# A change to a kernel

A Trainium2 kernel in raw Bass. Each change is traced through the code before it is run; then its result is given, and at the end why.

## The inputs

From the reference program:

~~~python
kernel_name = 'mk_xattn_seq_d1_seqx_r8_836d87'
~~~

The reference program's inputs, by name, type and shape:

~~~text
x: float32 [128, 64, 128]
ctx_1024: float32 [128, 64, 128]
L0_xattn_Wq: float32 [128, 1024]
L0_xattn_Wk: float32 [128, 1024]
L0_xattn_Wv: float32 [128, 1024]
L0_xattn_Wo: float32 [1024, 128]
L0_xattn_bo: float32 [128]
L0_xattn_W1: float32 [128, 512]
L0_xattn_b1: float32 [512]
L0_xattn_W2: float32 [512, 128]
L0_xattn_b2: float32 [128]
~~~

## The kernel

This version passes the check below. Parts that the changes do not touch are left out, as marked.

~~~python
from contextlib import ExitStack
import concourse.bass as bass
from concourse import mybir
FP32 = mybir.dt.float32
FP32R = mybir.dt.float32r
ALU = mybir.AluOpType
ACT = mybir.ActivationFunctionType
AX = mybir.AxisListType
def cross_attention_block(nc, x, context, wq, wk, wv, wo, bo, w1, b1, w2, b2, out):
    sequences, length, dim = x.shape
    inner = wq.shape[1]
    ff = w1.shape[1]
    d_head = 64
    P = 128
    HP = inner // P
    FC = ff // P
# ... lines 17 to 19 left out
    GT = 2 * P
    HALF = HP // 2
# ... lines 22 to 25 left out
    FT = 4 * P
    FSTEPS = tokens // FT
    x_rows = x.rearrange("b l d -> (b l) d").rearrange("(t p) d -> p t d", p=P)
    block_rows = [[src.rearrange("b l d -> (b l) d")[:, 32 * q:32 * q + 32]
                   .rearrange("(t a p) d -> p t a d", a=4, p=32) for q in range(4)] for src in (x, context)]
    out_rows = out.rearrange("b l d -> (b l) d").rearrange("(t p) d -> p t d", p=P)
    with ExitStack() as outer:
        def sb(name, shape, dt=FP32, to=outer):
            return to.enter_context(nc.sbuf_tensor(name, shape, dt))
        def sem(name, to=outer):
# ... lines 36 to 43 stand in the diff
        b1_col, b2_col = sb("b1_col", [P, FC]), sb("b2_col", [P, 1])
        x1 = sb("x1", [P, PAIRS, dim])
# ... lines 46 to 53 stand in the diff
            probs = [sb(f"probs{n}", [P, 2 * HP, length], to=ctx) for n in range(2)]
            blocksT = [sb(f"blocksT{n}", [P, 4, Q, 2, HP], to=ctx) for n in range(2)]
            probsT = [sb(f"probsT{n}", [P, 4, Q, 2, HP], to=ctx) for n in range(2)]
            wq_f, wk_f, wv_f = blocksT[0][:, 0:2], blocksT[0][:, 2:4], blocksT[1][:, 0:2]
            wo_f = blocksT[1][:, 2:4]
            wq_f, wk_f, wv_f = (w.rearrange("p a b c d -> p (a b c d)") for w in (wq_f, wk_f, wv_f))
            wo_f = wo_f.rearrange("p a b c d -> p (a b c d)").rearrange("p (h n) -> p h n", h=HP)
            wvT = [probsT[0][:, 2 * odd:2 * odd + 2].rearrange("p a b c d -> p (a b c d)")
                   .rearrange("p (h n) -> p h n", h=HP) for odd in range(2)]
            top = [sb(f"top{n}", [P, 2 * HP], to=ctx) for n in range(2)]
# ... lines 64 to 85 stand in the diff
            bias_added = sem("bias_added", ctx)
            proj_ready = sem("proj_ready", ctx)
            proj_act = sem("proj_act", ctx)
            proj_dve = sem("proj_dve", ctx)
            scores_ready = sem("scores_ready", ctx)
            top_ready = sem("top_ready", ctx)
            shifted = sem("shifted", ctx)
# ... lines 93 to 98 left out
            last_turned = sem("last_turned", ctx)
            probsT_act = sem("probsT_act", ctx)
            probsT_dve = sem("probsT_dve", ctx)
# ... lines 102 to 118 stand in the diff
            up_bank, down_bank, in_bank, back_bank = bank[0:4], proj_bank[2], bank[6], out_bank
            copied = sem("copied", ctx)
# ... lines 121 to 127 left out
            down_ready = sem("down_ready", ctx)
            yT_ready = sem("yT_ready", ctx)
# ... lines 130 to 147 stand in the diff
                    def load_blocks(of, t, n):
                        for q in range(4):
                            sp.dma_start(blocks[of][n][q * Q:(q + 1) * Q, :, :, :],
                                         block_rows[of][q][:, bass.ds(t, 2), :, :]).then_inc(arrived[of][n], 16)
# ... lines 152 to 162 stand in the diff
                    with nc.allow_non_contiguous_dma(reason="512 biases, once"):
                        sp.dma_start(b1_col[:, :], b1.rearrange("(c p) -> p c", p=P)).then_inc(biases_loaded, 16)
                        sp.dma_start(b2_col[:, :], b2.rearrange("(p o) -> p o", o=1)).then_inc(biases_loaded, 16)
                    sp.dma_start(w1_f[:, :], w1).then_inc(w12_loaded, 16)
                    sp.dma_start(w2_f[:, :, :], w2.rearrange("(c p) n -> p c n", p=P)).then_inc(w12_loaded, 16)
                    def load_x1(q):
                        ts = slice(q * PAIRS // 4, (q + 1) * PAIRS // 4)
                        sp.dma_start(x1[:, ts, :], x_rows[:, ts, :]).then_inc(x1_loaded, 16)
                    def load(i, n):
                        sp.wait_ge(inputs_turned, 4 * i + 2 * n - 2)
                        for of in range(2):
                            load_blocks(of, i * 4 + 2 * n, n)
                    def move(g, n):
                        sp.wait_ge(probs_turned, 4 * g + 4)
                        if not isinstance(g, int) or g > 1:
                            sp.wait_ge(out_ready, 2 * g - 2)
# ... lines 179 to 197 left out
                    with sp.Fori(0, FSTEPS // 2) as i:
                        for n in range(2):
                            sp.wait_ge(y_ready, 2 * i + n + 1)
                            sp.dma_start(out_rows[:, bass.ds(i * 8 + 4 * n, 4), :],
                                         y[n][:, :, :]).then_inc(stored[n], 16)
                    for n in range(2):
                        sp.wait_ge(stored[n], 16 * (FSTEPS // 2))
                @block.gpsimd
                def _(pool):
                    def add_bias(i, n):
                        at = x1[:, bass.ds(i * 4 + 2 * n, 2), :]
# ... lines 209 to 218 stand in the diff
                                                cT_hi[n][:, :, 0:length].bitcast(FP32),
                                                ALU.subtract).then_inc(lo_ready, 1)
                    def normalise(i, j):
                        p = 4 * i + j
                        for h in range(2):
                            s = slice(h * HP, (h + 1) * HP)
                            v = probs[j % 2][:, s, :]
                            pool.wait_ge(exp_ready, 2 * p + h + 1)
                            pool.wait_ge(inverse_ready, 2 * p + h + 1)
                            nc.gpsimd.tensor_tensor(
                                v, v, inverse[j % 2][:, s].unsqueeze(2).broadcast_to([P, HP, length]),
                                ALU.mult).then_inc(probs_ready, 1)
# ... lines 231 to 233 left out
                    nc.gpsimd.memset(ident[:, :], 0.0).then_inc(zeroed, 1)
                    pool.wait_ge(zeroed, 1)
# ... lines 236 to 249 stand in the diff
                        if j % 2:
                            add_bias(0, j // 2)
# ... lines 252 to 260 stand in the diff
                        normalise(ROUNDS - 1, j)
                    add_bias(ROUNDS - 1, 1)
                    pool.wait_ge(proj_ready, proj_made(PAIRS - 3, 7))
                    pool.wait_ge(w12_loaded, 32)
                    nc.gpsimd.tensor_copy(w1_hi[:, :], w1_f[:, :]).then_inc(w12_hi, 1)
                    nc.gpsimd.tensor_copy(w2_hi[:, :, :], w2_f[:, :, :]).then_inc(w12_hi, 1)
                    pool.wait_ge(w12_hi, 1)
                    nc.gpsimd.tensor_tensor(w1_lo[:, :], w1_f[:, :], w1_hi[:, :].bitcast(FP32),
                                            ALU.subtract).then_inc(w12_ready, 1)
                    pool.wait_ge(w12_hi, 2)
                    nc.gpsimd.tensor_tensor(w2_lo[:, :, :], w2_f[:, :, :], w2_hi[:, :, :].bitcast(FP32),
                                            ALU.subtract).then_inc(w12_ready, 1)
                    for j in range(2, 4):
                        normalise(ROUNDS - 1, j)
                    pool.wait_ge(out_added, PAIRS)
                    with pool.Fori(0, (FSTEPS - 6) // 2) as i:
                        for n in range(2):
# ... lines 278 to 328 stand in the diff
                            w_lo = vo_lo[:, odd, hs, :].rearrange("p h n -> p (h n)")
                            nc.tensor.matmul(proj_bank[n][:, :], c_hi, w_hi, start=True, stop=False)
                            nc.tensor.matmul(proj_bank[n][:, :], c_hi, w_lo, start=False, stop=False)
                            nc.tensor.matmul(proj_bank[n][:, :], c_lo, w_hi, start=False,
                                             stop=True).then_inc(proj_ready, 1)
                    def attend(p, j):
                        if isinstance(p, int) and p >= PAIRS - 2:
# ... lines 336 to 339 left out
                        pe.wait_ge(*taken(p, 2))
                        pe.wait_ge(*taken(p, 3))
                        if not isinstance(p, int) or p > 0:
                            pe.wait_ge(out_added, p)
                        for h in range(HP):
                            for b in range(2):
                                last = nc.tensor.matmul(out_bank[b * length:(b + 1) * length, 0:dim],
# ... lines 347 to 349 left out
                        last.then_inc(out_ready, 1)
                    def turn_last(t, h):
                        pe.wait_ge(probs_ready, 2 * (PAIRS - 2 + t) + h + 1)
                        pe.wait_ge(*taken(PAIRS - 1, 2 * t + h))
                        for n in range(HALF):
                            at = 2 * (h * HALF + n)
                            last = nc.tensor.transpose(
                                proj_bank[2 * t + h][:, n * P:(n + 1) * P],
                                probs[t][:, at:at + 2, :].rearrange("p s k -> p (s k)"), ident[:, :])
                        last.then_inc(last_turned, 1)
                    def step(i, j, more):
                        p, g = 4 * i + j, j // 2
                        if not isinstance(p, int) or p >= 4:
                            attend(p - 4, j)
                        make_cvo(i, j)
# ... lines 365 to 376 stand in the diff
                        else:
                            pe.wait_ge(copied, t - 4)
                        if before:
                            pe.wait_ge(x1_lo_ready, t)
                        for s in range(4):
                            src = x1[:, 4 * t + s, :] if isinstance(t, int) else x1_in[n][:, s, :]
                            last = nc.tensor.transpose(in_bank[:, s * P:(s + 1) * P], src, ident[:, :])
                        last.then_inc(x1_turned, 1)
                    def up(t, n, before, chunks=range(FC)):
# ... lines 386 to 389 left out
                        for c in chunks:
                            if before:
                                pe.wait_ge(hidden_ready, FC * t - FC + c + 1)
                            cols = slice(c * P, (c + 1) * P)
# ... lines 394 to 397 left out
                    def down(t, n, before):
# ... lines 399 to 402 left out
                        for c in range(FC):
                            pe.wait_ge(hidden_hi_ready, FC * t + c + 1)
                            nc.tensor.matmul(down_bank[:, :], w2_hi[:, c, :], hidden_hi[n][:, c, :], start=c == 0, stop=False)
                            nc.tensor.matmul(down_bank[:, :], w2_lo[:, c, :], hidden_hi[n][:, c, :], start=False, stop=False)
                            pe.wait_ge(hidden_lo_ready, FC * t + c + 1)
                            last = nc.tensor.matmul(down_bank[:, :], w2_hi[:, c, :], hidden_lo[n][:, c, :],
                                                    start=False, stop=c == FC - 1)
                        last.then_inc(down_ready, 1)
                    def turn_y(t, n, before):
# ... lines 412 to 416 left out
                        for s in range(4):
                            last = nc.tensor.transpose(back_bank[:, s * P:(s + 1) * P], yT[n][:, s * P:(s + 1) * P],
# ... lines 419 to 445 stand in the diff
                        for j in range(4):
                            step(i, j, True)
# ... lines 448 to 453 left out
                    for c in range(2):
                        pe.wait_ge(shifted, 2 * PAIRS - 1 + c)
# ... lines 456 to 492 left out
                    down(t + 1, 1, True)
                    turn_y(t, 0, True)
# ... lines 495 to 522 stand in the diff
                        act.wait_ge(shifted, 2 * p + h + 1)
                        nc.scalar.activation(v, v, ACT.Exp, scale=SCALE).then_inc(exp_ready, 1)
                    def take_cvo(i, j, n):
                        p = 4 * i + j
                        act.wait_ge(proj_ready, proj_made(p, n))
                        src = proj_bank[n][:, :].rearrange("p (h n) -> p h n", h=4)
                        odd, hs = n // 2, slice(4 * (n % 2), 4 * (n % 2) + 4)
                        nc.scalar.activation(cvo[j][0:length, odd, hs, :], src[0:length], ACT.Copy)
                        nc.scalar.activation(cvo[j][length:P, 1 - odd, hs, :], src[length:P],
                                             ACT.Copy).then_inc(proj_act, 1)
                    def take_last(t):
                        act.wait_ge(last_turned, 2 * t + 1)
                        nc.scalar.activation(probsT[1][:, :, :, t, 0:HALF].rearrange("p a q h -> p h a q"),
                                             proj_bank[2 * t][:, :].rearrange("p (h a q) -> p h a q", h=HALF, q=Q),
                                             ACT.Copy).then_inc(probsT_act, 1)
                    def step(i, j, more):
# ... lines 539 to 553 stand in the diff
                    def gelu(t, n):
                        for c in range(FC):
                            act.wait_ge(up_ready, FC * t + c + 1)
# ... lines 557 to 562 left out
                    def forward(t, n, before):
                        if before:
                            act.wait_ge(hidden_lo_ready, FC * t - FC)
# ... lines 566 to 569 left out
                    def round_vo(n):
                        act.wait_ge(vo_ready, n + 1)
# ... lines 572 to 598 stand in the diff
                        for j in range(4):
                            step(i, j, True)
# ... lines 601 to 616 left out
                    act.wait_ge(hidden_lo_ready, FC * t)
                    gelu(t + 1, 1)
                    add_b2(t, 0)
# ... lines 620 to 632 stand in the diff
                        v = score_bank[h][:, :].rearrange("p (s k) -> p s k", k=length)
                        dve.wait_ge(scores_ready, 2 * p + h + 1)
                        nc.vector.reduce_max(top[j % 2][:, s], v, AX.X).then_inc(top_ready, 1)
                        if not isinstance(p, int) or p > 1:
                            dve.wait_ge(probs_turned, 2 * p + h - 3)
                        dve.wait_ge(top_ready, 2 * p + h + 1)
                        nc.vector.tensor_tensor(probs[j % 2][:, s, :], v,
                                                top[j % 2][:, s].unsqueeze(2).broadcast_to([P, HP, length]),
                                                ALU.subtract).then_inc(shifted, 1)
                    def take_cvo(i, j):
                        p = 4 * i + j
                        dve.wait_ge(proj_ready, proj_made(p, 3))
                        src = proj_bank[3][:, :].rearrange("p (h n) -> p h n", h=4)
# ... lines 646 to 662 stand in the diff
                            dve.wait_ge(moved[g], (p - j) * 64)
                        for h in range(2):
                            hs = slice(h * HALF, (h + 1) * HALF)
                            dve.wait_ge(probs_ready, 2 * p + h + 1)
                            nc.vector.transpose(
                                blocksT[g][:, :, :, j % 2, hs].rearrange("p b q h -> p h b q"),
                                probs[j % 2][:, h * HP:(h + 1) * HP, :].rearrange(
# ... lines 670 to 676 left out
                    def take_last(t):
                        dve.wait_ge(last_turned, 2 * t + 2)
                        nc.vector.tensor_copy(probsT[1][:, :, :, t, HALF:HP].rearrange("p a q h -> p h a q"),
                                              proj_bank[2 * t + 1][:, :].rearrange("p (h a q) -> p h a q", h=HALF, q=Q)
                                              ).then_inc(probsT_dve, 1)
                    def add_output(p, groups):
                        dve.wait_ge(bias_added, groups)
                        dve.wait_ge(out_ready, p + 1)
                        at = x1[:, bass.ds(p, 1), :].rearrange("p o n -> p (o n)")
                        nc.vector.tensor_tensor(at, out_bank[:, 0:dim], at, ALU.add).then_inc(out_added, 1)
# ... lines 687 to 695 stand in the diff
                        if not static or p >= 4:
                            add_output(p - 4, 2 * i + g - 1)
                        if static and p == PAIRS - 1:
                            split_x1(0, 0)
                        if not static or 0 < p < PAIRS - 1:
                            turn_blocks(p - 1, (j + 3) % 4)
# ... lines 702 to 709 stand in the diff
                                                ALU.subtract).then_inc(x1_lo_ready, 1)
                    def split_hidden(t, n, chunks):
                        for c in chunks:
                            dve.wait_ge(hidden_ready, FC * t + c + 1)
                            nc.vector.tensor_copy(hidden_hi[n][:, c, :], hidden[n][:, c, :]).then_inc(hidden_hi_ready, 1)
                            dve.wait_ge(hidden_hi_ready, FC * t + c + 1)
                            nc.vector.tensor_tensor(hidden_lo[n][:, c, :], hidden[n][:, c, :],
                                                    hidden_hi[n][:, c, :].bitcast(FP32),
                                                    ALU.subtract).then_inc(hidden_lo_ready, 1)
# ... lines 719 to 724 left out
                    def forward(t, n, last):
                        split_hidden(t, n, range(FC - 1))
                        if not last:
                            split_x1(t + 1, 1 - n)
                        split_hidden(t, n, range(FC - 1, FC))
                    def split_vo(n):
                        hs = slice(4 * (n % 2), 4 * (n % 2) + 4)
# ... lines 732 to 762 stand in the diff
                        for j in range(4):
                            step(i, j, True)
# ... lines 765 to 809 left out
~~~

## The check

Each version is built for the chip and then run in the instruction-level simulator with its race detector on. The run must end, and the outputs must be finite and agree with the reference within bounds. A version can fail by a data race, a semaphore race, a deadlock, NaN or inf, wrong values, a read of memory that it has not written, or a refusal by the build. The simulator fills memory that was never written with NaN and refuses most reads of bytes that still belong to an earlier tile.

## Change 1, to the kernel above

~~~diff
--- before.py
+++ after.py
@@ -36,8 +36,7 @@
             return to.enter_context(nc.semaphore(name))
         bank = [outer.enter_context(nc.psum_tensor(f"bank{n}", [P, BANK], FP32)) for n in range(8)]
         ident = sb("ident", [P, P])
-        wq_hi, wq_lo = sb("wq_hi", [P, inner], FP32R), sb("wq_lo", [P, inner], FP32R)
-        wk_hi, wk_lo = sb("wk_hi", [P, inner], FP32R), sb("wk_lo", [P, inner], FP32R)
+        m_hi, m_lo = sb("m_hi", [P, HP, 2, dim], FP32R), sb("m_lo", [P, HP, 2, dim], FP32R)
         vo_hi, vo_lo = sb("vo_hi", [P, 2, HP, dim], FP32R), sb("vo_lo", [P, 2, HP, dim], FP32R)
         w1_f, w2_f = sb("w1_f", [P, ff]), sb("w2_f", [P, FC, dim])
         bo_all = sb("bo_all", [P, dim])
@@ -46,8 +45,6 @@
         with ExitStack() as ctx:
             blocks = [[sb(f"{of}_blocks{n}", [P, 2, 4, Q], to=ctx) for n in range(2)] for of in "xc"]
             turned = [[sb(f"{of}_turned{n}", [P, 2, P], to=ctx) for n in range(2)] for of in "xc"]
-            xT_hi = [sb(f"xT_hi{n}", [P, GT], FP32R, ctx) for n in range(2)]
-            xT_lo = [sb(f"xT_lo{n}", [P, GT], FP32R, ctx) for n in range(2)]
             cT_hi = [sb(f"cT_hi{n}", [P, 2, 3 * length], FP32R, ctx) for n in range(2)]
             cT_lo = [sb(f"cT_lo{n}", [P, 2, 3 * length], FP32R, ctx) for n in range(2)]
             cvo = [sb(f"cvo{n}", [P, 2, HP, dim], to=ctx) for n in range(4)]
@@ -64,22 +61,21 @@
             total = [sb(f"total{n}", [P, 2 * HP], to=ctx) for n in range(2)]
             inverse = [sb(f"inverse{n}", [P, 2 * HP], to=ctx) for n in range(2)]
             score_bank, proj_bank, out_bank = bank[0:2], bank[2:6], bank[7]
-            vo_bank = [bank[0], bank[1], bank[7], bank[6]]
+            vo_bank = [bank[6], bank[7], bank[0], bank[1]]
             wq_loaded, wk_loaded = sem("wq_loaded", ctx), sem("wk_loaded", ctx)
             wv_loaded, wo_loaded = [sem(f"wv_loaded{n}", ctx) for n in range(2)], sem("wo_loaded", ctx)
             w12_loaded, w12_hi = sem("w12_loaded", ctx), sem("w12_hi", ctx)
             w12_ready = sem("w12_ready", ctx)
             biases_loaded = sem("biases_loaded", ctx)
             zeroed, ident_ready = sem("zeroed", ctx), sem("ident_ready", ctx)
-            wv_turned = sem("wv_turned", ctx)
-            wvT_padded = sem("wvT_padded", ctx)
-            wvT_act, wvT_dve = sem("wvT_act", ctx), sem("wvT_dve", ctx)
+            padded = sem("padded", ctx)
+            w_turned = sem("w_turned", ctx)
+            w_act, w_dve = sem("w_act", ctx), sem("w_dve", ctx)
             vo_ready = sem("vo_ready", ctx)
             weights_hi = sem("weights_hi", ctx)
             weights_lo = sem("weights_lo", ctx)
             arrived = [[sem(f"{of}_arrived{n}", ctx) for n in range(2)] for of in "xc"]
             x1_loaded = sem("x1_loaded", ctx)
-            kT_zeroed = sem("kT_zeroed", ctx)
             inputs_turned = sem("inputs_turned", ctx)
             hi_ready = sem("hi_ready", ctx)
             lo_ready = sem("lo_ready", ctx)
@@ -102,17 +98,18 @@
             out_ready = sem("out_ready", ctx)
             out_added = sem("out_added", ctx)
             with ExitStack() as place:
-                qT = [sb(f"qT{n}", [P, HP, GT], to=place) for n in range(2)]
                 kT = [sb(f"kT{n}", [P, HP, 2, 4, length], to=place) for n in range(2)]
+                wqT = sb("wqT", [P, HP, dim], to=place)
+                wkT = [sb(f"wkT{odd}", [P, HP, dim], to=place) for odd in range(2)]
             hidden = [sb(f"hidden{n}", [P, FC, FT], to=ctx) for n in range(2)]
             hidden_hi = [sb(f"hidden_hi{n}", [P, FC, FT], FP32R, ctx) for n in range(2)]
             hidden_lo = [sb(f"hidden_lo{n}", [P, FC, FT], FP32R, ctx) for n in range(2)]
             x1_in = [blocksT[0][:, n, :, :, :].rearrange("p q t h -> p (q t h)").rearrange(
                 "p (t n) -> p t n", t=4) for n in range(2)]
-            w1_hi, w1_lo = (w[:, 0:ff] for w in (wk_hi, wk_lo))
-            w2_hi, w2_lo = (w[:, ff:2 * ff].rearrange("p (c n) -> p c n", c=FC) for w in (wk_hi, wk_lo))
-            x1T_hi = [wq_hi[:, n * FT:(n + 1) * FT] for n in range(2)]
-            x1T_lo = [wq_lo[:, n * FT:(n + 1) * FT] for n in range(2)]
+            m_flat = [w[:, :, :, :].rearrange("p h s n -> p (h s n)") for w in (m_hi, m_lo)]
+            x1T_hi, x1T_lo = ([w[:, n * FT:(n + 1) * FT] for n in range(2)] for w in m_flat)
+            w1_hi, w1_lo = (w[:, 2 * FT:2 * FT + ff] for w in m_flat)
+            w2_hi, w2_lo = (w[:, 2 * FT + ff:2 * FT + 2 * ff].rearrange("p (c n) -> p c n", c=FC) for w in m_flat)
             yT = [blocksT[1][:, n, :, :, :].rearrange("p q t h -> p (q t h)") for n in range(2)]
             y = [blocksT[1][:, 2 + n, :, :, :].rearrange("p q t h -> p (q t h)").rearrange(
                 "p (t n) -> p t n", t=4) for n in range(2)]
@@ -130,18 +127,18 @@
             y_turned = sem("y_turned", ctx)
             y_ready = sem("y_ready", ctx)
             stored = [sem(f"stored{n}", ctx) for n in range(2)]
-            def steps_without_qk(p):
+            def steps_without_keys(p):
                 return 1 if isinstance(p, int) and p == PAIRS - 1 else 0
             def proj_made(p, n):
                 if isinstance(p, int) and p < 0:
                     return 4 * p + 8 + n - 3
-                return 8 * p + 8 + n + 1 - 4 * steps_without_qk(p)
+                return 8 * p + 8 + n + 1 - 4 * steps_without_keys(p)
             def taken(p, n):
                 if isinstance(p, int) and p < 0:
                     return (proj_dve, p + 3) if n == 7 else (proj_act, 3 * p + 6 + n - 3)
                 if n % 4 == 3:
-                    return proj_dve, 2 * p + 2 + n // 4 + 1 - steps_without_qk(p)
-                return proj_act, 6 * p + 6 + (n + 1 if n < 3 else n) - 3 * steps_without_qk(p)
+                    return proj_dve, 2 * p + 2 + n // 4 + 1 - steps_without_keys(p)
+                return proj_act, 6 * p + 6 + (n + 1 if n < 3 else n) - 3 * steps_without_keys(p)
             with nc.Block() as block:
                 @block.sync
                 def _(sp):
@@ -152,11 +149,11 @@
                     for n in range(2):
                         half = slice(n * inner // 2, (n + 1) * inner // 2)
                         sp.dma_start(wv_f[:, half], wv[:, half]).then_inc(wv_loaded[n], 16)
+                    sp.dma_start(wk_f[:, :], wk).then_inc(wk_loaded, 16)
+                    sp.dma_start(wq_f[:, :], wq).then_inc(wq_loaded, 16)
                     sp.dma_start(wo_f[:, :, :], wo.rearrange("(h p) n -> p h n", p=P)).then_inc(wo_loaded, 16)
+                    load_blocks(1, 0, 0)
                     load_blocks(0, 0, 0)
-                    sp.dma_start(wq_f[:, :], wq).then_inc(wq_loaded, 16)
-                    load_blocks(1, 0, 0)
-                    sp.dma_start(wk_f[:, :], wk).then_inc(wk_loaded, 16)
                     load_blocks(0, 2, 1)
                     load_blocks(1, 2, 1)
                     sp.dma_start(bo_all[:, :], bo.partition_broadcast(P)).then_inc(biases_loaded, 16)
@@ -209,10 +206,7 @@
                         nc.gpsimd.tensor_tensor(at, at, bo_all[:, :].unsqueeze(1).broadcast_to([P, 2, dim]),
                                                 ALU.add).then_inc(bias_added, 1)
                     def split_inputs(i, n):
-                        pool.wait_ge(hi_ready, 4 * i + 2 * n + 1)
-                        nc.gpsimd.tensor_tensor(xT_lo[n][:, :], turned[0][n][:, :, :].rearrange("p t n -> p (t n)"),
-                                                xT_hi[n][:, :].bitcast(FP32), ALU.subtract).then_inc(lo_ready, 1)
-                        pool.wait_ge(hi_ready, 4 * i + 2 * n + 2)
+                        pool.wait_ge(hi_ready, 2 * i + n + 1)
                         nc.gpsimd.tensor_tensor(cT_lo[n][:, :, 0:P], turned[1][n][:, :, :],
                                                 cT_hi[n][:, :, 0:P].bitcast(FP32), ALU.subtract)
                         nc.gpsimd.tensor_tensor(cT_lo[n][:, :, P:P + length], turned[1][n][:, :, 0:length],
@@ -236,14 +230,12 @@
                     nc.gpsimd.affine_select(out=ident[:, :], in_=ident[:, :], compare_op=ALU.not_equal,
                                             fill=1.0, base=0, pattern=[[-1, P]],
                                             channel_multiplier=1).then_inc(ident_ready, 1)
-                    for n in range(2):
-                        nc.gpsimd.memset(kT[n][:, :, :, :, :], 0.0).then_inc(kT_zeroed, 1)
                     split_inputs(0, 0)
                     split_inputs(0, 1)
                     for j in range(4):
+                        normalise(0, j)
                         if j % 2:
                             split_inputs(1, j // 2)
-                        normalise(0, j)
                         if j == 1:
                             pool.wait_ge(biases_loaded, 48)
                             pool.wait_ge(x1_loaded, 64)
@@ -252,9 +244,9 @@
                     add_bias(1, 0)
                     with pool.Fori(1, ROUNDS - 1) as i:
                         for j in range(4):
+                            normalise(i, j)
                             if j % 2:
                                 split_inputs(i + 1, j // 2)
-                            normalise(i, j)
                             if j % 2:
                                 add_bias(i + j // 2, 1 - j // 2)
                     for j in range(2):
@@ -278,51 +270,48 @@
                             copy_x1(2 * i + n + 5, 1 - n)
                 @block.tensor
                 def _(pe):
-                    def first_qk(which):
-                        pe.wait_ge(weights_lo, 4 if which else 1)
-                        pe.wait_ge(lo_ready, 1 + which)
+                    def first_keys(which):
+                        pe.wait_ge(lo_ready, 1)
                         for n in range(4):
                             if which:
                                 pe.wait_ge(*taken(-2, 4 + n))
-                            make_qk(0, which, n)
-                    def make_qk(n, which, bank_no):
-                        hi, lo = (wq_hi, wq_lo) if which == 0 else (wk_hi, wk_lo)
-                        if which == 0:
-                            in_hi, in_lo = xT_hi[n][:, :], xT_lo[n][:, :]
-                        else:
-                            in_hi, in_lo = cT_hi[n][:, :, 0:P], cT_lo[n][:, :, 0:P]
-                        to = proj_bank[bank_no]
-                        for h in range(2):
-                            cols = slice((2 * bank_no + h) * P, (2 * bank_no + h + 1) * P)
-                            o = to[:, h * GT:(h + 1) * GT]
-                            o = o if which == 0 else o.rearrange("p (t n) -> p t n", t=2)
-                            nc.tensor.matmul(o, hi[:, cols], in_hi, start=True, stop=False)
-                            nc.tensor.matmul(o, hi[:, cols], in_lo, start=False, stop=False)
-                            last = nc.tensor.matmul(o, lo[:, cols], in_hi, start=False, stop=True)
+                            else:
+                                pe.wait_ge(weights_lo, 5 + n)
+                            make_keys(0, which, n)
+                    def make_keys(n, which, bank_no):
+                        h = HALF * which + bank_no
+                        to = proj_bank[bank_no][:, :].rearrange("p (t s k) -> p t s k", t=2, k=length)
+                        in_hi, in_lo = (w[n][:, :, 0:P].rearrange("p t (b k) -> p t b k", b=2)
+                                        for w in (cT_hi, cT_lo))
+                        for odd in range(2):
+                            o = to[:, :, 1:3, :] if odd else to[:, :, 0:4:3, :]
+                            nc.tensor.matmul(o, m_hi[:, h, odd, :], in_hi, start=True, stop=False)
+                            nc.tensor.matmul(o, m_hi[:, h, odd, :], in_lo, start=False, stop=False)
+                            last = nc.tensor.matmul(o, m_lo[:, h, odd, :], in_hi, start=False, stop=True)
                         last.then_inc(proj_ready, 1)
                     def scores(i, j):
                         p, g = 4 * i + j, j // 2
-                        for h in range(HP):
-                            if h % HALF == 0 and (not isinstance(p, int) or p > 0):
-                                pe.wait_ge(shifted, 2 * p - 1 + h // HALF)
-                            if j % 2 == 0 and h % 2 == 0:
-                                pe.wait_ge(*taken(p - 1, 4 + h // 2))
+                        if j % 2 == 0:
+                            pe.wait_ge(inputs_turned, 4 * i + 2 * g + 1)
+                            pe.wait_ge(*taken(p - 1, 6))
+                            pe.wait_ge(*taken(p - 1, 7))
+                        for half in range(2):
+                            if not isinstance(p, int) or p > 0:
+                                pe.wait_ge(shifted, 2 * p - 1 + half)
                             for b in range(2):
-                                at = (j % 2) * P + b * length
                                 last = nc.tensor.matmul(
-                                    score_bank[h // HALF][b * length:(b + 1) * length,
-                                                          (h % HALF) * P:(h % HALF + 1) * P],
-                                    qT[g][:, h, at:at + length],
-                                    kT[g][:, h, j % 2, 2 * b:2 * b + 2, :].rearrange("p s k -> p (s k)"),
+                                    score_bank[half][b * length:(b + 1) * length, :],
+                                    turned[0][g][:, j % 2, b * length:(b + 1) * length],
+                                    kT[g][:, half * HALF:(half + 1) * HALF, j % 2, 2 * b:2 * b + 2, :]
+                                    .rearrange("p h s k -> p h (s k)"),
                                     start=True, stop=True)
-                            if h % HALF == HALF - 1:
-                                last.then_inc(scores_ready, 1)
+                            last.then_inc(scores_ready, 1)
                     def make_cvo(i, j):
                         p, g = 4 * i + j, j // 2
-                        pe.wait_ge(lo_ready, 4 * i + 2 * g + 2)
+                        pe.wait_ge(lo_ready, 2 * i + g + 1)
                         for n in range(4):
                             odd, hs = n // 2, slice(4 * (n % 2), 4 * (n % 2) + 4)
-                            pe.wait_ge(*taken(p - 1, n if steps_without_qk(p) else 4 + n))
+                            pe.wait_ge(*taken(p - 1, n if steps_without_keys(p) else 4 + n))
                             rows = slice(odd * length, odd * length + P)
                             c_hi, c_lo = cT_hi[g][:, j % 2, rows], cT_lo[g][:, j % 2, rows]
                             w_hi = vo_hi[:, odd, hs, :].rearrange("p h n -> p (h n)")
@@ -365,12 +354,12 @@
                         scores(i, j)
                         if more or j < 2:
                             for n in range(4):
-                                qk_bank(i, j, n)
-                    def qk_bank(i, j, n):
+                                key_bank(i, j, n)
+                    def key_bank(i, j, n):
                         p, g = 4 * i + j, j // 2
-                        pe.wait_ge(lo_ready, 4 * i + 2 * g + 3 + j % 2)
+                        pe.wait_ge(lo_ready, 2 * i + g + 2)
                         pe.wait_ge(*taken(p, n))
-                        make_qk((g + 1) % 2, j % 2, n)
+                        make_keys((g + 1) % 2, j % 2, n)
                     def turn_x1(t, n, before):
                         if isinstance(t, int):
                             pe.wait_ge(out_added, 4 * t + 4)
@@ -419,27 +408,37 @@
                                                        ident[:, :])
                         last.then_inc(y_turned, 1)
                     pe.wait_ge(ident_ready, 1)
-                    for h in range(HP):
-                        if h % 4 == 0:
-                            pe.wait_ge(wv_loaded[h // 4], 16)
-                        last = nc.tensor.transpose(score_bank[h // 4][:, (h % 4) * P:(h % 4 + 1) * P],
-                                                   wv_f[:, h * P:(h + 1) * P], ident[:, :])
-                        if h % 4 == 3:
-                            last.then_inc(wv_turned, 1)
-                    pe.wait_ge(wvT_padded, 2)
+                    for w, (src, at) in enumerate(((wv_f, 0), (wk_f, 2), (wq_f, 4))):
+                        for h in range(HP):
+                            if w == 0 and h % 4 == 0:
+                                pe.wait_ge(wv_loaded[h // 4], 16)
+                            if w and h == 0:
+                                pe.wait_ge((wk_loaded, wq_loaded)[w - 1], 16)
+                            last = nc.tensor.transpose(bank[at + h // 4][:, (h % 4) * P:(h % 4 + 1) * P],
+                                                       src[:, h * P:(h + 1) * P], ident[:, :])
+                            if h % 4 == 3:
+                                last.then_inc(w_turned, 1)
+                    pe.wait_ge(padded, 4)
                     pe.wait_ge(wo_loaded, 16)
+                    pe.wait_ge(w_act, 1)
+                    pe.wait_ge(w_dve, 1)
                     for odd in range(2):
                         for h in range(HP):
-                            if odd == 0 and h % 4 == 0:
-                                pe.wait_ge(*((wvT_act, 1) if h == 0 else (wvT_dve, 1)))
                             last = nc.tensor.matmul(vo_bank[2 * odd + h // 4][:, (h % 4) * P:(h % 4 + 1) * P],
                                                     wvT[odd][:, h, :], wo_f[:, h, :], start=True, stop=True)
                             if h % 4 == 3:
                                 last.then_inc(vo_ready, 1)
-                    first_qk(0)
-                    first_qk(1)
-                    pe.wait_ge(weights_lo, 6)
-                    pe.wait_ge(kT_zeroed, 2)
+                    pe.wait_ge(w_act, 3)
+                    pe.wait_ge(w_dve, 3)
+                    for h in range(HP):
+                        for odd in range(2):
+                            at = (2 * h + odd) % 4
+                            last = nc.tensor.matmul(proj_bank[h // 2][:, at * P:(at + 1) * P],
+                                                    wkT[odd][:, h, :], wqT[:, h, :], start=True, stop=True)
+                        if h % 2:
+                            last.then_inc(vo_ready, 1)
+                    first_keys(0)
+                    first_keys(1)
                     for j in range(4):
                         step(0, j, True)
                     with pe.Fori(1, ROUNDS - 1) as i:
@@ -495,28 +494,15 @@
                     turn_y(t + 1, 1, True)
                 @block.scalar
                 def _(act):
-                    def round_inputs(of, i, n):
-                        act.wait_ge(inputs_turned, 4 * i + 2 * n + 1 + of)
-                        t = turned[of][n]
-                        if of == 0:
-                            nc.scalar.activation(xT_hi[n][:, :], t[:, :, :].rearrange("p t n -> p (t n)"),
-                                                 ACT.Copy).then_inc(hi_ready, 1)
-                        else:
-                            nc.scalar.activation(cT_hi[n][:, :, 0:P], t[:, :, :], ACT.Copy)
-                            nc.scalar.activation(cT_hi[n][:, :, P:P + length], t[:, :, 0:length],
-                                                 ACT.Copy).then_inc(hi_ready, 1)
-                    def take_q(n, bank_no, made):
+                    def round_inputs(i, n):
+                        act.wait_ge(inputs_turned, 4 * i + 2 * n + 2)
+                        nc.scalar.activation(cT_hi[n][:, :, 0:P], turned[1][n][:, :, :], ACT.Copy)
+                        nc.scalar.activation(cT_hi[n][:, :, P:P + length], turned[1][n][:, :, 0:length],
+                                             ACT.Copy).then_inc(hi_ready, 1)
+                    def take_keys(n, which, bank_no, made):
                         act.wait_ge(proj_ready, made)
-                        nc.scalar.activation(qT[n][:, 2 * bank_no:2 * bank_no + 2, :],
-                                             proj_bank[bank_no][:, :].rearrange("p (h t) -> p h t", h=2),
-                                             ACT.Copy).then_inc(proj_act, 1)
-                    def take_k(n, bank_no, made):
-                        act.wait_ge(proj_ready, made)
-                        k = kT[n][:, 2 * bank_no:2 * bank_no + 2, :, :, :].rearrange("p h t s k -> p (h t) s k")
-                        src = proj_bank[bank_no][:, :].rearrange("p (m s k) -> p m s k", s=2, k=length)
-                        nc.scalar.activation(k[0:d_head, :, 0:4:3, :], src[0:d_head], ACT.Copy)
-                        nc.scalar.activation(k[d_head:P, :, 1:3, :], src[d_head:P],
-                                             ACT.Copy).then_inc(proj_act, 1)
+                        nc.scalar.activation(kT[n][:, HALF * which + bank_no, :, :, :].rearrange("p t s k -> p (t s k)"),
+                                             proj_bank[bank_no][:, :], ACT.Copy).then_inc(proj_act, 1)
                     def exponentials(i, j, h):
                         p = 4 * i + j
                         v = probs[j % 2][:, h * HP:(h + 1) * HP, :]
@@ -539,15 +525,13 @@
                         p, g = 4 * i + j, j // 2
                         for n in range(3):
                             take_cvo(i, j, n)
-                        if more and j % 2:
-                            act.wait_ge(proj_ready, proj_made(p, 3))
-                            for of in range(2):
-                                round_inputs(of, i + 1, g)
-                        for n in ([4, 0, 5, 1, 6] if j % 2 else [4, 5, 6, 0, 1]):
+                        for n in ([4, 5, 6, 0, 1] if j % 2 else [4, 5, 6, 0, 1]):
                             if n < 2:
                                 exponentials(i, j, n)
                             elif more or j < 2:
-                                (take_k if j % 2 else take_q)((g + 1) % 2, n - 4, proj_made(p, n))
+                                take_keys((g + 1) % 2, j % 2, n - 4, proj_made(p, n))
+                        if more and j % 2:
+                            round_inputs(i + 1, g)
                     def round_x1(t, n):
                         act.wait_ge(x1_turned, t + 1)
                         nc.scalar.activation(x1T_hi[n][:, :], in_bank[:, :], ACT.Copy).then_inc(x1_hi_ready, 1)
@@ -572,27 +556,25 @@
                         nc.scalar.activation(vo_hi[:, n // 2, 4 * (n % 2):4 * (n % 2) + 4, :],
                                              vo_bank[n][:, :].rearrange("p (h n) -> p h n", h=4),
                                              ACT.Copy).then_inc(weights_hi, 1)
-                    act.wait_ge(wv_turned, 1)
-                    src = score_bank[0][:, :].rearrange("p (h n) -> p h n", h=4)
-                    nc.scalar.activation(wvT[0][0:d_head, 0:4, :], src[0:d_head], ACT.Copy)
-                    nc.scalar.activation(wvT[1][d_head:P, 0:4, :], src[d_head:P], ACT.Copy).then_inc(wvT_act, 1)
-                    round_inputs(0, 0, 0)
-                    act.wait_ge(wq_loaded, 16)
-                    nc.scalar.activation(wq_hi[:, :], wq_f[:, :], ACT.Copy).then_inc(weights_hi, 1)
-                    round_vo(0)
-                    round_vo(1)
-                    act.wait_ge(wk_loaded, 16)
-                    nc.scalar.activation(wk_hi[:, :], wk_f[:, :], ACT.Copy).then_inc(weights_hi, 1)
-                    round_inputs(1, 0, 0)
-                    round_vo(2)
-                    round_vo(3)
-                    for n in range(3):
-                        take_q(0, n, proj_made(-2, 4 + n))
-                    act.wait_ge(kT_zeroed, 2)
-                    for n in range(3):
-                        take_k(0, n, proj_made(-1, 4 + n))
-                    round_inputs(0, 0, 1)
-                    round_inputs(1, 0, 1)
+                    for w, (src, to) in enumerate(((bank[0], wvT), (bank[2], wkT))):
+                        src = src[:, :].rearrange("p (h n) -> p h n", h=4)
+                        act.wait_ge(w_turned, 2 * w + 1)
+                        nc.scalar.activation(to[0][0:d_head, 0:4, :], src[0:d_head], ACT.Copy)
+                        nc.scalar.activation(to[1][d_head:P, 0:4, :], src[d_head:P], ACT.Copy).then_inc(w_act, 1)
+                    act.wait_ge(w_turned, 5)
+                    nc.scalar.activation(wqT[:, 0:4, :], bank[4][:, :].rearrange("p (h n) -> p h n", h=4),
+                                         ACT.Copy).then_inc(w_act, 1)
+                    round_inputs(0, 0)
+                    for n in range(4):
+                        round_vo(n)
+                    for n in range(4):
+                        act.wait_ge(vo_ready, n + 5)
+                        nc.scalar.activation(m_hi[:, 2 * n:2 * n + 2, :, :].rearrange("p h s n -> p (h s n)"),
+                                             proj_bank[n][:, :], ACT.Copy).then_inc(weights_hi, 1)
+                    for which in range(2):
+                        for n in range(3):
+                            take_keys(0, which, n, proj_made(which - 2, 4 + n))
+                    round_inputs(0, 1)
                     for j in range(4):
                         step(0, j, True)
                     with act.Fori(1, ROUNDS - 1) as i:
@@ -620,13 +602,14 @@
                     add_b2(t + 1, 1)
                 @block.vector
                 def _(dve):
-                    def turn_inputs(of, i, n):
-                        dve.wait_ge(arrived[of][n], 64 * i + 64)
+                    def turn_inputs(i, n):
                         if not isinstance(i, int) or i > 0:
-                            dve.wait_ge(lo_ready, 4 * i + 2 * n - 2)
-                        nc.vector.transpose(turned[of][n][:, :, :].rearrange("p t n -> p (t n)"),
-                                            blocks[of][n][:, :, :, :].rearrange("p t a n -> p (t a n)")
-                                            ).then_inc(inputs_turned, 1)
+                            dve.wait_ge(lo_ready, 2 * i + n - 1)
+                        for of in range(2):
+                            dve.wait_ge(arrived[of][n], 64 * i + 64)
+                            nc.vector.transpose(turned[of][n][:, :, :].rearrange("p t n -> p (t n)"),
+                                                blocks[of][n][:, :, :, :].rearrange("p t a n -> p (t a n)")
+                                                ).then_inc(inputs_turned, 1)
                     def shift(i, j, h):
                         p = 4 * i + j
                         s = slice(h * HP, (h + 1) * HP)
@@ -646,17 +629,10 @@
                         nc.vector.tensor_copy(cvo[j][0:length, 1, HALF:HP, :], src[0:length])
                         nc.vector.tensor_copy(cvo[j][length:P, 0, HALF:HP, :],
                                               src[length:P]).then_inc(proj_dve, 1)
-                    def take_q(n, made):
+                    def take_keys(n, which, made):
                         dve.wait_ge(proj_ready, made)
-                        nc.vector.tensor_copy(qT[n][:, HP - 2:HP, :],
-                                              proj_bank[3][:, :].rearrange("p (h t) -> p h t", h=2)
-                                              ).then_inc(proj_dve, 1)
-                    def take_k(n, made):
-                        dve.wait_ge(proj_ready, made)
-                        k = kT[n][:, HP - 2:HP, :, :, :].rearrange("p h t s k -> p (h t) s k")
-                        src = proj_bank[3][:, :].rearrange("p (m s k) -> p m s k", s=2, k=length)
-                        nc.vector.tensor_copy(k[0:d_head, :, 0:4:3, :], src[0:d_head])
-                        nc.vector.tensor_copy(k[d_head:P, :, 1:3, :], src[d_head:P]).then_inc(proj_dve, 1)
+                        nc.vector.tensor_copy(kT[n][:, HALF * which + 3, :, :, :].rearrange("p t s k -> p (t s k)"),
+                                              proj_bank[3][:, :]).then_inc(proj_dve, 1)
                     def turn_blocks(p, j):
                         g = j // 2
                         if not isinstance(p, int) or p >= 4:
@@ -687,9 +663,6 @@
                     def step(i, j, more):
                         p, g = 4 * i + j, j // 2
                         static = isinstance(p, int)
-                        if more and j % 2:
-                            for of in range(2):
-                                turn_inputs(of, i + 1, g)
                         if not static or p > 0:
                             invert_sums(p - 1, (j + 1) % 2, 0)
                             invert_sums(p - 1, (j + 1) % 2, 1)
@@ -702,8 +675,10 @@
                         take_cvo(i, j)
                         shift(i, j, 0)
                         shift(i, j, 1)
+                        if more and j % 2:
+                            turn_inputs(i + 1, g)
                         if more or j < 2:
-                            (take_k if j % 2 else take_q)((g + 1) % 2, proj_made(p, 7))
+                            take_keys((g + 1) % 2, j % 2, proj_made(p, 7))
                     def split_x1(t, n):
                         dve.wait_ge(x1_hi_ready, t + 1)
                         nc.vector.tensor_tensor(x1T_lo[n][:, :], in_bank[:, :], x1T_hi[n][:, :].bitcast(FP32),
@@ -732,31 +707,33 @@
                         nc.vector.tensor_tensor(
                             vo_lo[:, n // 2, hs, :], vo_bank[n][:, :].rearrange("p (h n) -> p h n", h=4),
                             vo_hi[:, n // 2, hs, :].bitcast(FP32), ALU.subtract).then_inc(weights_lo, 1)
-                    nc.vector.memset(wvT[0][d_head:P, :, :], 0.0).then_inc(wvT_padded, 1)
-                    nc.vector.memset(wvT[1][0:d_head, :, :], 0.0).then_inc(wvT_padded, 1)
-                    dve.wait_ge(wv_turned, 2)
-                    src = score_bank[1][:, :].rearrange("p (h n) -> p h n", h=4)
-                    nc.vector.tensor_copy(wvT[0][0:d_head, 4:8, :], src[0:d_head])
-                    nc.vector.tensor_copy(wvT[1][d_head:P, 4:8, :], src[d_head:P]).then_inc(wvT_dve, 1)
-                    turn_inputs(0, 0, 0)
-                    dve.wait_ge(weights_hi, 1)
-                    nc.vector.tensor_tensor(wq_lo[:, :], wq_f[:, :], wq_hi[:, :].bitcast(FP32),
-                                            ALU.subtract).then_inc(weights_lo, 1)
-                    turn_inputs(1, 0, 0)
-                    for n in range(2):
-                        dve.wait_ge(weights_hi, 2 + n)
-                        split_vo(n)
-                    dve.wait_ge(weights_hi, 4)
-                    nc.vector.tensor_tensor(wk_lo[:, :], wk_f[:, :], wk_hi[:, :].bitcast(FP32),
-                                            ALU.subtract).then_inc(weights_lo, 1)
-                    for n in range(2, 4):
-                        dve.wait_ge(weights_hi, 3 + n)
-                        split_vo(n)
-                    take_q(0, proj_made(-2, 7))
-                    dve.wait_ge(kT_zeroed, 2)
-                    take_k(0, proj_made(-1, 7))
-                    turn_inputs(0, 0, 1)
-                    turn_inputs(1, 0, 1)
+                    for w in (wvT, wkT):
+                        nc.vector.memset(w[0][d_head:P, :, :], 0.0).then_inc(padded, 1)
+                        nc.vector.memset(w[1][0:d_head, :, :], 0.0).then_inc(padded, 1)
+                    for w, (src, to) in enumerate(((bank[1], wvT), (bank[3], wkT))):
+                        src = src[:, :].rearrange("p (h n) -> p h n", h=4)
+                        dve.wait_ge(w_turned, 2 * w + 2)
+                        nc.vector.tensor_copy(to[0][0:d_head, 4:8, :], src[0:d_head])
+                        nc.vector.tensor_copy(to[1][d_head:P, 4:8, :], src[d_head:P]).then_inc(w_dve, 1)
+                    dve.wait_ge(w_turned, 6)
+                    nc.vector.tensor_copy(wqT[:, 4:8, :], bank[5][:, :].rearrange("p (h n) -> p h n", h=4)).then_inc(w_dve, 1)
+                    turn_inputs(0, 0)
+                    for n in range(4):
+                        hs = slice(4 * (n % 2), 4 * (n % 2) + 4)
+                        dve.wait_ge(weights_hi, 1 + n)
+                        nc.vector.tensor_tensor(
+                            vo_lo[:, n // 2, hs, :], vo_bank[n][:, :].rearrange("p (h n) -> p h n", h=4),
+                            vo_hi[:, n // 2, hs, :].bitcast(FP32), ALU.subtract).then_inc(weights_lo, 1)
+                    for n in range(4):
+                        hs = slice(2 * n, 2 * n + 2)
+                        dve.wait_ge(weights_hi, 5 + n)
+                        nc.vector.tensor_tensor(
+                            m_lo[:, hs, :, :].rearrange("p h s n -> p (h s n)"), proj_bank[n][:, :],
+                            m_hi[:, hs, :, :].rearrange("p h s n -> p (h s n)").bitcast(FP32),
+                            ALU.subtract).then_inc(weights_lo, 1)
+                    for which in range(2):
+                        take_keys(0, which, proj_made(which - 2, 7))
+                    turn_inputs(0, 1)
                     for j in range(4):
                         step(0, j, True)
                     with dve.Fori(1, ROUNDS - 1) as i:
~~~

### Trace

1. The hunks in order:
 - Weights: `wq_hi/lo`, `wk_hi/lo` become `m_hi/m_lo` [P, HP, 2, dim].
 - `xT_hi/xT_lo` go.
 - `vo_bank` becomes banks 6, 7, 0, 1. New semaphores are `padded`, `w_turned`, `w_act`, `w_dve`; `kT_zeroed` goes.
 - `place` holds kT, wqT, wkT in place of qT, kT. The FFN aliases move into `m_flat`.
 - `steps_without_keys` is a rename.
 - SP: load order.
 - Pool: x split and kT memset dropped, `lo_ready` recounted, `normalise` put before `split_inputs`.
 - PE: `first_keys`, `make_keys`, `scores`, waits, prologue.
 - ACT: `round_inputs`, `take_keys`, step order, prologue.
 - DVE: `turn_inputs` moved late in the step, `take_keys`, prologue.

2. Sizes. HP = 8, since one `proj_bank` holds 4 heads of 128 and there are two halves. Each of m_hi and m_lo is 8*2*128*4 = 8 KiB, 16 KiB together, replacing four of 4 KiB. xT frees 4 KiB. `place` was 16+32 = 48 KiB and is now 32+12 = 44 KiB; the hidden buffers after it take 6*8 = 48 KiB. No growth.

3. The algebra. `matmul(..., wkT[odd][:, h, :], wqT[:, h, :])` gives M[dk, dq] for head 2h+odd, because the other 64 rows of `wkT[odd]` are zero. `make_keys` uses M as lhsT with cT, so the result is [dq, key]. `scores` uses `turned[0][g]` [dq, query] as lhsT. That is x Wq Wk^T c, as required. Column order: even heads go to `to[:, :, 0:4:3, :]` (b0 at s=0, b1 at s=3), odd heads to 1:3, the same places the removed `take_k` used. Layout is kept, and since every row of kT is now written, the lost memset leaves no unwritten byte.

4. PSUM flags. In `make_keys` the even group finishes before the odd group's start=True clears the bank's bits. The Trainium skill's PSUM page says only bits are cleared, not data, so the even columns survive. In `scores` b=0 and b=1 write different quadrants with single matmuls. 4*128 = 512 fp32 columns is one bank.

5. Is the operand shape of `scores` legal? The output is [64, 512] and the moving operand [128, 4, 128]; both hold 512 columns. h strides 512 elements, and s,k is a contiguous 128. The Trainium skill does not say whether differing ranks are refused. A small residual risk stands.

6. Prologue PE banks. Transposes: wv to 0,1; wk to 2,3; wq to 4,5; `w_turned` reaches 6. vo matmuls wait for `w_act` 1 and `w_dve` 1, which free banks 0 and 1; banks 6 and 7 are fresh. M matmuls wait for both at 3, which free banks 2 to 5. `padded` 4 covers all four memsets. `vo_ready` goes 1..4 for vo, 5..8 for M; ACT waits for `n + 5`, and `(2 * h + odd) % 4` matches the flattened (h s n).

7. Could `first_keys(0)` overwrite a bank still being split? `wait_ge(weights_lo, 5 + n)` follows DVE's m_lo for bank n, itself behind `weights_hi` 5+n, so both readers are done. Head n lies in M group n//2, which is no later than n. `first_keys(1)` uses groups 2 and 3, complete since `weights_lo` 8. Its bank waits are `taken(-2, 4..7)` = proj_act 1,2,3 and proj_dve 1; ACT waits for proj_made(-2,4) = 1. This agrees. Scores at p=0 write banks 0 and 1, whose vo splits are `weights_lo` 3 and 4, behind the 8 already met.

8. Prologue deadlock? ACT `round_inputs(0, 0)` waits for inputs_turned 2; DVE turns both right after its copies, from loads that nothing blocks. Pool then gives lo_ready 1. ACT and DVE do `take_keys` for both halves, then DVE `turn_inputs(0, 1)` gives 4 and ACT gives hi_ready 2. No cycle.

9. Counts in the loop. hi_ready and lo_ready are 2i+n+1. `key_bank` at group 2i+g needs the next group split: 2i+g+2. p=0 asks 2, met by group 1. At i=1, j=2: asks 5, group index 4 = (2,0), split after `normalise(1, 1)`. At the last round, j=0,1: asks 2(ROUNDS-1)+2, the total. SP's `4 * i + 2 * n - 2` still equals both turns of (i-1, n), now consecutive.

10. Reuse of turned[0][g], now read by `scores` directly. `turn_inputs(i + 1, g)` follows `shift(i, j, 1)` at j=2g+1, which waited for scores_ready 2p+2; the last reader is complete. turned[1]: `lo_ready, 2 * i + n - 1` equals the count after split (i-1, n).

11. Reuse of cT_hi[g]. ACT `round_inputs(i + 1, g)` waits for inputs_turned, behind DVE's wait on the scores of this step; PE issues `make_cvo` before `scores`, and the TensorE page says matmuls complete in order. Keys in this step read the other buffer. Pool's cT_lo write is behind hi_ready. Closed.

12. kT reuse: `take_keys` into kT[(g+1)%2] waits for key matmuls issued after that buffer's scores. Before reading, `scores` waits for `taken(p - 1, 6)` and `(p - 1, 7)`; each engine increments in its own order, so the even half from step p-2 is covered. At p=0 these are proj_act 6 and proj_dve 2.

13. New ordering cycle? For odd p: Pool `normalise(p)` needs inverse(p), from the start of DVE step p+1, before that step's `turn_blocks`. The split of group γ+2 is needed first by PE keys in step p+1. DVE reaches inverse(p) after step p, whose keys need only the earlier split. ACT's `round_inputs` at its end waits for DVE's late turn, which stands after scores(p) and itself waits for the split of (i, g) and for the loads. DVE `turn_blocks(p-1)` needs `normalise(p-1)`, with only older splits before it. SP's `load` and `move` loop is left out; the turn waits by at most one step, and nothing printed forms a cycle.

14. FFN aliases: x1T 0:1024, w1 1024:1536, w2 1536:2048 fit m's 2048. Pool writes w1/w2 after `proj_made(PAIRS - 3, 7)`, the last read of M. x1T now overlays M, read until PAIRS-3 rather than PAIRS-4 for the old wq. ACT's write follows PE's `x1_turned`; its place is left out, but DVE first uses it at `p == PAIRS - 1`. hidden over kT is written after `up`, and `up_bank` needs the last shifts.

15. Forecast: bank, semaphore and buffer checks close. The riskiest new access is the direct read of turned[0][g] by `scores`, closed by `turn_inputs` standing after `shift(i, j, 1)`. What remains is the rank mismatch of step 5 and the unseen lines of steps 13 and 14. The version is expected to pass.

Verdict before the run: it passes the check (chance of passing: 83 in 100).

### Result

The version passed the check.

## Why change 1 passed

A near version failed with a data race:

~~~text
RaceCondition: Serialization hazard (Pool instruction with Q7 core 4 writing SBUF partitions 64-79 then Pool instruction with Q7 core 0 writing SBUF partitions 64-79): the earlier instruction is Pool instruction #7 and engine Pool is only synchronized with Pool instructions through #5 when the current instruction issues; two Q7 cores both reading, or both writing, the same 16 SBUF partitions at the same time can corrupt data and hang the Pool engine (seen on trn2 hardware). Make the Pool engine wait for the earlier instruction's completion before it issues the current one.
Earlier instruction:
[cut]
~~~

From that version to this one:

~~~diff
--- before.py
+++ after.py
@@ -231,6 +231,4 @@
                                             fill=1.0, base=0, pattern=[[-1, P]],
                                             channel_multiplier=1).then_inc(ident_ready, 1)
-                    nc.gpsimd.memset(wkT[0][d_head:P, :, :], 0.0).then_inc(padded, 1)
-                    nc.gpsimd.memset(wkT[1][0:d_head, :, :], 0.0).then_inc(padded, 1)
                     split_inputs(0, 0)
                     split_inputs(0, 1)
@@ -710,6 +708,7 @@
                             vo_lo[:, n // 2, hs, :], vo_bank[n][:, :].rearrange("p (h n) -> p h n", h=4),
                             vo_hi[:, n // 2, hs, :].bitcast(FP32), ALU.subtract).then_inc(weights_lo, 1)
-                    nc.vector.memset(wvT[0][d_head:P, :, :], 0.0).then_inc(padded, 1)
-                    nc.vector.memset(wvT[1][0:d_head, :, :], 0.0).then_inc(padded, 1)
+                    for w in (wvT, wkT):
+                        nc.vector.memset(w[0][d_head:P, :, :], 0.0).then_inc(padded, 1)
+                        nc.vector.memset(w[1][0:d_head, :, :], 0.0).then_inc(padded, 1)
                     for w, (src, to) in enumerate(((bank[1], wvT), (bank[3], wkT))):
                         src = src[:, :].rearrange("p (h n) -> p h n", h=4)
~~~

The easiest place to break was the zeroing of the padded halves, `wkT[0][d_head:P]` and `wkT[1][0:d_head]`. The near version did it on Pool, straight after `affine_select` on `ident[:, :]`, with no wait between.

In a Pool compute instruction the cores count from the operand's start partition. `ident` starts at 0, so core 4 writes 64-79; `wkT[0][d_head:P]` starts at 64, so core 0 writes 64-79. That fits the message's pair. Its "only synchronized with Pool instructions through #5" likely means the `ident` memset, covered by `pool.wait_ge(zeroed, 1)`, with #7 the `affine_select`; the pair's text is cut.

The rule comes from the message. The GPSIMD page agrees that consecutive Pool instructions are no barrier between cores.

Here `for w in (wvT, wkT):` issues all four memsets on the Vector engine, and `pe.wait_ge(padded, 4)` holds the matmuls until all have finished. The printed Pool operands (`ident`, `cT_lo`, `probs`, `x1`, `w1_hi`, `w2_hi` and their low parts among them) all start at partition 0, so each core keeps its own partitions. The old kernel's Pool memsets of `kT` started at 0 too.

On a chip. No chip run of this version is shown, and a pass in the simulator leaves that open.

The trace in hindsight. Steps 6 to 12 carry the pass: the recounts agree, such as `weights_lo` 5+n, `proj_act` 6 with `proj_dve` 2 at p=0, and 2i+g+2 for keys. Step 6 counted `padded` 4 but never asked which engine runs the memsets or where Pool operands start, which is what separates this version from the near one. The result settles step 5's doubt about operand ranks in `scores`: the build took them. Step 13 (the `load` and `move` loop) and step 14 (the place of ACT's first write to `x1T_hi`) rested on left-out lines; the simulator run met no deadlock or race there.

To carry over. When a change adds or moves memsets of partition halves, check which engine issues them: on Pool, a write that starts at 64 after a write that starts at 0 and also covers partitions 64-79 puts two Q7 cores on the same partitions unless Pool waits for the earlier instruction's completion.
